# A change to a kernel

A Trainium2 kernel in Tile. Each change is traced through the code before it is run; then its result is given, and at the end why.

## The inputs

From the reference program:

~~~python
kernel_name = 'mk_adj_preln_d4_adj_64_105c52'
~~~

The reference program's inputs, by name, type and shape:

~~~text
x: float32 [3327, 64]
adj: float32 [3327, 3327]
L0_gnn_att_W: float32 [128, 1]
L0_gnn_att_b: float32 [1]
L1_gnn_weight: float32 [64, 64]
L1_gnn_bias: float32 [64]
L2_gnn_W_gat: float32 [64, 64]
L2_gnn_a_gat: float32 [128, 1]
L2_gnn_w_ih_e: float32 [192, 128]
L2_gnn_w_hh_e: float32 [192, 64]
L2_gnn_b_ih_e: float32 [192]
L2_gnn_b_hh_e: float32 [192]
L2_gnn_w_ih_n: float32 [192, 64]
L2_gnn_w_hh_n: float32 [192, 64]
L2_gnn_b_ih_n: float32 [192]
L2_gnn_b_hh_n: float32 [192]
L3_gnn_r: float32 [1]
L3_gnn_w_att: float32 [128, 1]
L3_gnn_b_att: float32 [1]
~~~

## The kernel

This version passes the check below. Parts that the changes do not touch are left out, as marked.

~~~python
import math
from contextlib import ExitStack
import concourse.bass as bass
import concourse.tile as tile
from concourse import mybir
from concourse.masks import make_identity
from concourse._compat import with_exitstack
F32 = mybir.dt.float32
BF = mybir.dt.bfloat16
F8 = mybir.dt.float8e4
AF = mybir.ActivationFunctionType
OP = mybir.AluOpType
AX = mybir.AxisListType
PSUM = bass.MemoryType.PSUM
N = 3327
P = 128
T = 26
NP = T * P
D = 64
BK = 416
LN2 = math.log(2.0)
MIN_NORM = 1e-15
CLIP = 1.0 - 1e-7
LN_EPS = 1e-5
G0, G1, G2, G3 = -0.3851200397, -1.4315723663, 0.0289761757, 1.8129648238
X2_MIN = 22.0
ARTANH_CLIP = 0.5 * math.log((2.0 - 2.0 ** -23) * 2.0 ** 23)
@with_exitstack
def tile_gnn4(ctx: ExitStack, tc: tile.TileContext, x, adjT, att0, b0, w1, bias1, w_gat, a_gat,
              wih_e, whh_e, bih_e, bhh_e, wih_n, whh_n, bih_n, bhh_n, r3, att3, b3, out):
    nc = tc.nc
    V, G, A, PE = nc.vector, nc.gpsimd, nc.scalar, nc.tensor
    const = ctx.enter_context(tc.tile_pool(name="const", bufs=1))
    ident = const.tile([P, P], F32, name="ident")
    make_identity(nc, ident)
    offdiag = const.tile([P, P], F32, name="offdiag")
    V.tensor_scalar(offdiag, ident, -1.0, 1.0, op0=OP.mult, op1=OP.add)
    ones_bf = const.tile([P, P], BF, name="ones_bf")
    V.memset(ones_bf, 1.0)
    def column(value, name):
        t = const.tile([P, 1], F32, name=name)
        V.memset(t, value)
        return t
    one_c = column(1.0, "one_c")
    tiny_c = column(1e-19, "tiny_c")
    nodes = const.tile([P, T], F32, name="nodes")
    V.memset(nodes, 1.0)
    G.affine_select(out=nodes, in_=nodes, pattern=[[-P, T]], compare_op=OP.is_gt, fill=0.0,
                    base=N, channel_multiplier=-1)
    k_c = column(1.0 - 2.0 * G1, "k_c")
    shift_c = column(G2 - G1, "shift_c")
    X = const.tile([P, T, D], F32, name="X")
    X2 = X.rearrange("p (h t) d -> p h t d", h=2)
    dcol = const.tile([P, T], F32, name="dcol")
# ... lines 55 to 57 left out
    diag = const.tile([P, NP], BF, name="diag")
    G.tensor_tensor(diag.rearrange("p (t i) -> p t i", t=T), ident[:, None, :].to_broadcast([P, T, P]),
                    dcol[:, :, None].to_broadcast([P, T, P]), op=OP.mult)
    def wide(t, n=D):
        return t[:, :, None].to_broadcast([P, T, n])
    def bcast_rows(dram, n=1):
        return bass.AP(tensor=dram.tensor, offset=dram.offset, ap=[[0, P], [1, n]])
    def sqrt_(pool, src, name):
        s0 = pool.tile(list(src.shape), F32, name=name)
        rc = pool.tile(list(src.shape), F32, name=name + "_r")
        A.activation(s0, src, AF.Sqrt)
        V.reciprocal(rc, s0)
        V.tensor_mul(rc, rc, src)
        V.tensor_add(s0, s0, rc)
        V.tensor_scalar(s0, s0, 0.5, None, op0=OP.mult)
        return s0
    def norm_relu(pool, h, dst=None):
        s = pool.tile([P, T], F32, name="ln_s")
        V.reduce_sum(s, X, axis=AX.X)
        V.tensor_scalar(s, s, 1.0 / D, None, op0=OP.mult)
        V.tensor_sub(h, X, wide(s))
        sq = pool.tile([P, T, D], F32, name="ln_sq")
        V.tensor_mul(sq, h, h)
        v = pool.tile([P, T], F32, name="ln_v")
        V.reduce_sum(v, sq, axis=AX.X)
        V.tensor_scalar(v, v, 1.0 / D, LN_EPS, op0=OP.mult, op1=OP.add)
        sd = sqrt_(pool, v, "ln_sd")
        V.reciprocal(sd, sd)
        V.tensor_mul(h, h, wide(sd))
        if dst is not None:
            h = h.rearrange("p (o k) d -> p o k d", o=2)
        V.tensor_scalar(h if dst is None else dst, h, 0.0, None, op0=OP.max)
    def to_columns(psum, dst, src, rows, post=None):
        for t0 in range(0, T, 4):
            n = min(4, T - t0)
            pt = psum.tile([P, 4 * P], F32, name="pt")
            for k in range(n):
                PE.transpose(pt[:rows, k * P:(k + 1) * P], src[:, t0 + k, :], ident)
            A.activation(dst[:, t0 * P:(t0 + n) * P], pt[:rows, :n * P], AF.Copy)
    def to_rows(psum, src, rows, use):
        per = 512 // rows
        for t0 in range(0, T, per):
            n = min(per, T - t0)
            pt = psum.tile([P, 512], F32, name="pt")
            for k in range(n):
                PE.transpose(pt[:, k * rows:(k + 1) * rows], src[:, (t0 + k) * P:(t0 + k + 1) * P],
                             ident[:rows, :rows])
            use(t0, n, pt[:, :n * rows].rearrange("p (t d) -> p t d", d=rows))
    def split3(pool, src, name):
        shape = list(src.shape)
        rest = pool.tile(shape, F32, name=name + "_rest")
        parts = []
        for k in range(3):
            part = pool.tile(shape, BF, name=f"{name}_{k}")
            V.tensor_copy(part, src if k == 0 else rest)
            if k < 2:
                V.tensor_sub(rest, src if k == 0 else rest, part)
            parts.append(part)
        return parts
    def drop_diagonal(a, b, c0, w):
        lo, hi = max(b * P, c0), min((b + 1) * P, c0 + w)
        if lo < hi:
            s = a[:, lo - c0:hi - c0]
            G.tensor_tensor(s, s, offdiag[:, lo - b * P:hi - b * P], op=OP.mult,
                            **({"saturate": False} if a.dtype == F8 else {}))
    def move(tp, hs, x2, m, s, q, r, min_norm2, um, maxn2, isqc):
        def dot(a, b_, name):
            prod = tp.tile([P, T, D], F32, name="prod", bufs=2)
            V.tensor_mul(prod, a, b_)
            o = tp.tile([P, T], F32, name=name)
            V.reduce_sum(o, prod, axis=AX.X)
            return o
        def axpby(a, xx, b_, yy, name):
            o = tp.tile([P, T, D], F32, name=name)
            o2 = tp.tile([P, T, D], F32, name="prod", bufs=2)
            V.tensor_mul(o, xx, wide(a))
            V.tensor_mul(o2, yy, wide(b_))
            V.tensor_add(o, o, o2)
            return o
        ca = dot(hs, m, "ca")
        V.scalar_tensor_tensor(ca, ca, 2.0, s, op0=OP.mult, op1=OP.subtract)
        if q is not None:
            V.tensor_sub(ca, ca, q)
        bx = tp.tile([P, T], F32, name="bx")
        V.tensor_scalar(bx, x2, -1.0, 1.0, op0=OP.mult, op1=OP.add)
        vv = axpby(ca, hs, bx, m, "vv")
        f = tp.tile([P, T], F32, name="f")
        V.tensor_scalar(f, bx, MIN_NORM, None, op0=OP.max)
        th = tp.tile([P, T], F32, name="th")
        if r is None:
            V.tensor_mul(vv, vv, wide(f))
            p2 = dot(vv, vv, "p2")
            by = tp.tile([P, T], F32, name="by")
            V.tensor_scalar(by, p2, -1.0, 1.0, op0=OP.mult, op1=OP.add)
            g = tp.tile([P, T], F32, name="g")
            V.tensor_scalar(g, by, MIN_NORM, None, op0=OP.max)
            V.reciprocal(g, g)
            t = tp.tile([P, T], F32, name="t")
# ... lines 156 to 163 left out
            second = tp.tile([P, T, D], F32, name="second")
# ... lines 165 to 179 left out
        V.tensor_scalar(xy, xy, 2.0, 1.0, op0=OP.mult, op1=OP.add)
        a1 = tp.tile([P, T], F32, name="a1")
# ... lines 182 to 185 left out
        V.tensor_scalar(y2, y2, MIN_NORM, None, op0=OP.max)
# ... lines 187 to 189 left out
        V.tensor_scalar(n2, n2, maxn2, None, op0=OP.max)
# ... lines 191 to 197 left out
    def hyperbolic_series(att, b_att, r, min_norm, min_norm2, ok, masks=None):
        W = 512
        NF = 12
        with ExitStack() as st:
            pers = st.enter_context(tc.tile_pool(name="hs", bufs=1))
            rows = pers.tile([P, T, D + 1], F32, name="rows")
            hs = pers.tile([P, T, D], F32, name="hs")
            x2 = pers.tile([P, T], F32, name="x2")
            ia = pers.tile([P, T], F32, name="ia")
            XT = pers.tile([P, NP], F32, name="XT")
            ET = pers.tile([D, NP], BF, name="ET")
            FT = pers.tile([D, NP], BF, name="FT")
            pick = pers.tile([NF, P], BF, name="pick")
            right = pers.tile([P, T], F32, name="right")
            M = pers.tile([P, T, D + 1], F32, name="M")
            root = pers.tile([P, T], F32, name="root")
            maxn2 = pers.tile([P, 1], F32, name="maxn2")
            um = pers.tile([P, 1], F32, name="um")
            isqc = pers.tile([P, 1], F32, name="isqc")
            with tc.tile_pool(name="hsp", bufs=1) as tp, tc.tile_pool(name="hsps", bufs=2, space=PSUM) as ps:
                wlr = tp.tile([P, 2, D], F32, name="wlr")
                nc.sync.dma_start(wlr, bcast_rows(att, 2 * D).rearrange("p (k d) -> p k d", k=2))
                bcol = tp.tile([P, 1], F32, name="bcol")
                nc.scalar.dma_start(bcol, bcast_rows(b_att))
                E = tp.tile([P, T, D], F32, name="E")
                F = tp.tile([P, T, D], F32, name="F")
                G.memset(E, 0.0)
                G.memset(F, 0.0)
                pick32 = tp.tile([NF, P], F32, name="pick32")
# ... lines 227 to 230 left out
                def both(t, k, n):
                    return t.rearrange("p t (g c) -> p t g c", g=2)[:, :, :, k:k + n]
                def twice(t):
                    return t[:, :, None, :].to_broadcast([P, T, 2, t.shape[-1]])
                def parts3(x_, name):
                    o = tp.tile([P, T, 3], F32, name=name)
                    lo = tp.tile([P, T], F32, name=name + "_r")
                    pb = tp.tile([P, T], BF, name=name + "_b")
                    for k in range(3):
                        V.tensor_copy(pb, x_ if k == 0 else lo)
                        V.tensor_copy(o[:, :, k], pb)
                        if k < 2:
                            V.tensor_sub(lo, x_ if k == 0 else lo, o[:, :, k])
                    return o
                H = tp.tile([P, T, D], F32, name="H")
                norm_relu(tp, H)
                sq = tp.tile([P, T, D], F32, name="ln_sq")
# ... lines 248 to 253 left out
                else:
                    cc = tp.tile([P, 1], F32, name="cc")
# ... lines 256 to 264 left out
                good = tp.tile([P, T], F32, name="good")
# ... lines 266 to 269 left out
                ia2 = tp.tile([P, T], F32, name="ia2")
# ... lines 271 to 274 left out
                for t0 in range(0, T, 4):
                    n = min(4, T - t0)
                    pt = ps.tile([P, 4 * P], F32, name="pt")
# ... lines 278 to 293 left out
                z = tp.tile([P, T], F32, name="z")
                V.reciprocal(z, root)
                V.tensor_scalar(z, z, ARTANH_CLIP, None, op0=OP.mult)
                left = tp.tile([P, T], F32, name="left")
                for k, o in ((0, left), (1, right)):
                    sq = tp.tile([P, T, D], F32, name="ln_sq")
# ... lines 300 to 307 left out
            with tc.tile_pool(name="hsw", bufs=2) as wk, tc.tile_pool(name="hsps", bufs=3, space=PSUM) as ps, \
                    tc.tile_pool(name="hsacc", bufs=2, space=PSUM) as pa, \
# ... lines 310 to 312 left out
                K = len(tiles)
                acc, leftB, adjs, sigs, Ls, ys, later = {}, {}, {}, {}, {}, {}, {}
                def load(k):
                    c0, n, b2 = tiles[k]
                    adjs[k] = wk.tile([P, 2, W], F32, name="adj", bufs=4)[:, :, :n]
                    nc.sync.dma_start(adjs[k], adjT[2 * b2 * P:(2 * b2 + 2) * P, c0:c0 + n]
                                      .rearrange("(s p) i -> p s i", p=P))
                def left_of(k):
                    c0, n, b2 = tiles[k]
                    acc[c0] = pa.tile([P, W], F32, name="acc")
                    PE.matmul(acc[c0][:, :n], pick, FT[:NF, c0:c0 + n], start=True, stop=True)
                    leftB[c0] = wk.tile([P, W], F32, name="leftB")
                    V.tensor_copy(leftB[c0][:, :n], acc[c0][:, :n])
                def sigmoid(k):
                    c0, n, b2 = tiles[k]
                    sig = sigs[k] = wk.tile([P, 2, W], F32, name="sig", bufs=5)[:, :, :n]
# ... lines 329 to 338 left out
                def products(k):
                    c0, n, b2 = tiles[k]
                    L = Ls[k] = ps.tile([P, 2, W], F32, name="L")[:, :, :n]
                    blocks = [slice((2 * b2 + s) * P, (2 * b2 + s + 1) * P) for s in range(2)]
                    for s in range(2):
                        q = slice(s * D, (s + 1) * D)
                        PE.matmul(L[:, s, :], XT[q, blocks[s]], XT[q, c0:c0 + n], start=True, stop=False)
                    for s in range(2):
                        e = slice(s * 32, s * 32 + 9)
                        PE.matmul(L[:, s, :], ET[e, blocks[s]], FT[e, c0:c0 + n], start=False, stop=True)
                def square(k):
                    c0, n, b2 = tiles[k]
                    ys[k] = wk.tile([P, 2, W], F32, name="y")[:, :, :n]
                    A.activation(ys[k], Ls[k], AF.Square, scale=-0.5, bias=shift_c)
                def weights(k):
                    L, y, sig = Ls.pop(k), ys.pop(k), sigs[k]
                    V.scalar_tensor_tensor(L, y, G3, L, op0=OP.add, op1=OP.mult)
                    V.tensor_mul(sig, L, sig)
                def sums(k):
                    c0, n, b2 = tiles[k]
                    w = sigs.pop(k)
                    for s in range(2):
                        b = 2 * b2 + s
                        PE.matmul(acc[c0][:D + 1, :n], rows[:, b, :], w[:, s, :], start=b == 0, stop=b == T - 1)
                    if b2 == T // 2 - 1:
                        later[k + 2] = lambda: out_of(k, c0, n)
                def out_of(k, c0, n):
                    a = wk.tile([D + 1, W], F32, name="sum")
                    A.activation(a[:, :n], acc[c0][:D + 1, :n], AF.Copy)
                    later[k + 4] = lambda: back(k, c0, n, a)
                def back(k, c0, n, a):
                    for i in range(n // P):
                        PE.transpose(acc[c0][:, i * (D + 1):(i + 1) * (D + 1)], a[:, i * P:(i + 1) * P],
                                     ident[:D + 1, :D + 1])
                    later[k + 5] = lambda: to_m(c0, n)
                def to_m(c0, n):
                    t0, nt = c0 // P, n // P
                    A.activation(M[:, t0:t0 + nt, :], acc[c0][:, :nt * (D + 1)].rearrange(
                        "p (t d) -> p t d", d=D + 1), AF.Copy)
# ... lines 378 to 397 left out
            with tc.tile_pool(name="hse", bufs=1) as tp:
                def new(name):
                    return tp.tile([P, T], F32, name=name)
                def mul(name, a, b):
                    o = new(name)
                    V.tensor_mul(o, a, b)
                    return o
                def dot(a, b, name):
                    prod = tp.tile([P, T, D], F32, name="prod", bufs=2)
                    V.tensor_mul(prod, a, b)
                    o = new(name)
                    V.reduce_sum(o, prod, axis=AX.X)
                    return o
# ... lines 411 to 497 left out
                for a, b in ((hs, ah), (Mx, am)):
                    prod = tp.tile([P, T, D], F32, name="prod", bufs=2)
                    V.tensor_mul(prod, a, wide(b))
                    V.tensor_add(X, X, prod)
    def hyperbolic(att, b_att, r, min_norm, min_norm2):
        W = 2 * BK
        with ExitStack() as st:
            pers = st.enter_context(tc.tile_pool(name="hy", bufs=1))
            rows = pers.tile([P, T, D + 2], F32, name="rows")
            LdT = pers.tile([D + 2, NP], F32, name="LdT")
            L2T = pers.tile([D + 2, NP], F32, name="L2T")
            RT = pers.tile([D + 2, NP], F32, name="RT")
            leftB = pers.tile([P, NP], F32, name="leftB")
            accT = pers.tile([D + 2, NP], F32, name="accT")
            right = pers.tile([P, T], F32, name="right")
            floor = pers.tile([P, 1], F32, name="floor")
            um = pers.tile([P, 1], F32, name="um")
            maxn2 = pers.tile([P, 1], F32, name="maxn2")
            lns = pers.tile([P, 1], F32, name="lns")
            lnb = pers.tile([P, 1], F32, name="lnb")
# ... lines 518 to 520 left out
            with tc.tile_pool(name="hyp", bufs=1) as tp, tc.tile_pool(name="hyps", bufs=2, space=PSUM) as ps:
                w_l = tp.tile([D, 1], F32, name="w_l")
                w_r = tp.tile([D, 1], F32, name="w_r")
                nc.sync.dma_start(w_l, att[:D])
                nc.sync.dma_start(w_r, att[D:])
                bcol = tp.tile([P, 1], F32, name="bcol")
                nc.scalar.dma_start(bcol, bcast_rows(b_att))
                w_lb = tp.tile([D, P], F32, name="w_lb")
                V.tensor_copy(w_lb, w_l.to_broadcast([D, P]))
                H = tp.tile([P, T, D], F32, name="H")
                norm_relu(tp, H)
                sq = tp.tile([P, T, D], F32, name="sq")
# ... lines 533 to 541 left out
                else:
                    cc = tp.tile([P, 1], F32, name="cc")
# ... lines 544 to 547 left out
                    isqc = pers.tile([P, 1], F32, name="isqc")
# ... lines 549 to 560 left out
                rows2 = tp.tile([P, T, D + 2], F32, name="rows2")
# ... lines 562 to 564 left out
                z = tp.tile([P, T], F32, name="z")
                V.tensor_scalar(z, x2, floor, None, op0=OP.max)
                z = sqrt_(tp, z, "zs")
                zc = tp.tile([P, T], F32, name="zc")
                v = tp.tile([P, T], F32, name="zv")
                lu = tp.tile([P, T], F32, name="zlu")
                lv = tp.tile([P, T], F32, name="zlv")
# ... lines 572 to 581 left out
                xt = tp.tile([P, T, D], F32, name="xt")
# ... lines 583 to 585 left out
                sc = tp.tile([D + 2, 1], F32, name="sc")
# ... lines 587 to 589 left out
                xtT = tp.tile([D, NP], F32, name="xtT")
                to_columns(ps, xtT, xt, D)
                for k in range(NP // BK):
                    pl = ps.tile([P, BK], F32, name="pl")
                    PE.matmul(pl, w_lb, xtT[:, k * BK:(k + 1) * BK], start=True, stop=True)
                    V.tensor_copy(leftB[:, k * BK:(k + 1) * BK], pl)
                pr = ps.tile([P, T], F32, name="pr")
# ... lines 597 to 599 left out
            with tc.tile_pool(name="hyadj", bufs=3) as ap, tc.tile_pool(name="hyw", bufs=2) as wk, \
                    tc.tile_pool(name="hyps", bufs=3, space=PSUM) as ps, \
                    tc.tile_pool(name="hyacc", bufs=1, space=PSUM) as pa, \
                    tc.manual_schedule(engines={mybir.EngineType.Activation}):
                for c in range(NP // W):
                    c0 = c * W
                    acc = [pa.tile([D + 2, BK], F32, name=f"acc{h}") for h in range(2)]
                    for b2 in range(T // 2):
                        adj = ap.tile([P, 2, W], F32, name="adj")
                        nc.sync.dma_start(adj, adjT[2 * b2 * P:(2 * b2 + 2) * P, c0:c0 + W]
                                          .rearrange("(s p) i -> p s i", p=P))
                        sig = wk.tile([P, 2, W], F32, name="sig")
# ... lines 612 to 619 left out
                        for s in range(2):
                            b = 2 * b2 + s
                            dm = wk.tile([P, W], F32, name="dm")
                            df = wk.tile([P, W], F32, name="df")
                            for h in range(2):
                                cs = slice(c0 + h * BK, c0 + (h + 1) * BK)
                                hc = slice(h * BK, (h + 1) * BK)
                                den = ps.tile([P, BK], F32, name="den")
                                PE.matmul(den, LdT[:, b * P:(b + 1) * P], RT[:, cs], start=True, stop=True)
                                dd = ps.tile([P, BK], F32, name="dd")
# ... lines 630 to 633 left out
                            p = wk.tile([P, W], F32, name="p")
                            G.tensor_tensor(p, dm, df, op=OP.mult)
                            y = wk.tile([P, W], F32, name="y")
                            A.activation(y, p, AF.Ln, bias=tiny_c, scale=lns)
                            A.activation(y, y, AF.Exp, bias=lnb, scale=-0.5)
                            q = wk.tile([P, W], F32, name="q")
# ... lines 640 to 642 left out
                            z = wk.tile([P, W], F32, name="z")
                            V.tensor_mul(z, df, y)
                            V.tensor_scalar(z, z, -0.5, CLIP, op0=OP.mult, op1=OP.min)
                            v = wk.tile([P, W], F32, name="v")
# ... lines 647 to 649 left out
                        for s, (y, z, v) in enumerate(pair):
                            b = 2 * b2 + s
                            lu = wk.tile([P, W], F32, name="lu")
                            lv = wk.tile([P, W], F32, name="lv")
# ... lines 654 to 660 left out
                            w = wk.tile([P, W], F32, name="w")
# ... lines 662 to 667 left out
            with tc.tile_pool(name="hye", bufs=1) as tp, tc.tile_pool(name="hyps", bufs=2, space=PSUM) as ps:
                M = tp.tile([P, T, D + 2], F32, name="M")
# ... lines 670 to 672 left out
    def decay_sum():
        W = 4 * BK
        K = 128.0
        with ExitStack() as st:
            pers = st.enter_context(tc.tile_pool(name="dc", bufs=1))
            outT = pers.tile([D, NP], F32, name="outT")
            after = pers.tile([P, P], BF, name="after")
            ebias = pers.tile([P, 1], F32, name="ebias")
            V.memset(ebias, -K * LN2)
            bias = pers.tile([D, 1], F32, name="bias")
            nc.scalar.dma_start(bias, bias1)
            with tc.tile_pool(name="dcp", bufs=1) as tp, tc.tile_pool(name="dcps", bufs=2, space=PSUM) as ps:
                tri = tp.tile([P, P], F32, name="tri")
# ... lines 686 to 689 left out
                wt = tp.tile([D, D], F32, name="wt")
                nc.sync.dma_start(wt, w1)
                H = tp.tile([P, T, D], F32, name="H")
                norm_relu(tp, H)
                hT = tp.tile([D, NP], F32, name="hT")
                to_columns(ps, hT, H, D)
                sup = tp.tile([P, T, D], F32, name="sup")
                for t0 in range(0, T, 8):
                    n = min(8, T - t0)
                    pp = ps.tile([P, 8, D], F32, name="pp")
# ... lines 700 to 704 left out
            with tc.tile_pool(name="dcadj", bufs=4) as ap, tc.tile_pool(name="dcw", bufs=3) as wk, \
                    tc.tile_pool(name="dcps", bufs=2, space=PSUM) as ps, \
                    tc.tile_pool(name="dcacc", bufs=1, space=PSUM) as pa:
                for c in range(NP // W):
                    c0 = c * W
                    acc = [pa.tile([D, BK], F32, name=f"acc{h}") for h in range(4)]
                    S = None
                    for b in range(T - 1, -1, -1):
                        adj = ap.tile([P, W], F32, name="adj")
                        nc.sync.dma_start(adj, adjT[b * P:(b + 1) * P, c0:c0 + W])
                        mask = wk.tile([P, W], BF, name="mask")
                        V.tensor_scalar(mask, adj, 0.0, None, op0=OP.not_equal)
                        for g in range(2):
                            rk = ps.tile([P, 2, 512], F32, name="rk")
# ... lines 719 to 723 left out
                            e = wk.tile([P, 2, BK], F32, name="e")
                            A.activation(e, rk[:, :, :BK], AF.Exp, scale=-LN2, bias=ebias)
                            w = wk.tile([P, 2, BK], BF, name="w")
# ... lines 727 to 731 left out
                        if b:
                            S2 = wk.tile([P, W], BF, name="S")
# ... lines 734 to 737 left out
                            S = S2
                    for h in range(4):
                        A.activation(outT[:, c0 + h * BK:c0 + (h + 1) * BK], acc[h], AF.Identity, bias=bias)
            with tc.tile_pool(name="dcps", bufs=2, space=PSUM) as ps:
                to_rows(ps, outT, D, lambda t0, n, src: V.tensor_add(
                    X[:, t0:t0 + n, :], X[:, t0:t0 + n, :], src))
    def signed_gat():
        W = 2 * BK
        with ExitStack() as st:
            pers = st.enter_context(tc.tile_pool(name="gt", bufs=1))
            H = pers.tile([P, T, D], F32, name="H")
            hT = pers.tile([D, NP], F32, name="hT")
            ns = pers.tile([P, NP], F32, name="ns")
            cnt = pers.tile([P, NP], F32, name="cnt")
            val = pers.tile([P, NP], F32, name="val")
            bd = pers.tile([P, P], F32, name="bd")
            wpm = pers.tile([P, D], F32, name="wpm")
            a12 = pers.tile([P, P], F32, name="a12")
            swap = pers.tile([P, P], F32, name="swap")
# ... lines 757 to 762 left out
            acol = pers.tile([P, 2], F32, name="acol")
# ... lines 764 to 771 left out
            for k, wi, wh, bi, bh, rows_ in (("e", wih_e, whh_e, bih_e, bhh_e, 2 * D),
                                             ("n", wih_n, whh_n, bih_n, bhh_n, D)):
                wit = pers.tile([rows_, 3 * D], F32, name="wi" + k)
                wht = pers.tile([D, 3 * D], F32, name="wh" + k)
                bit = pers.tile([D, 3], F32, name="bi" + k)
                bht = pers.tile([D, 3], F32, name="bh" + k)
                brz = pers.tile([D, 3], F32, name="bs" + k)
# ... lines 779 to 784 left out
            with tc.tile_pool(name="gtp", bufs=1) as tp, tc.tile_pool(name="gtps", bufs=2, space=PSUM) as ps:
# ... lines 786 to 788 left out
            with tc.tile_pool(name="gtadj", bufs=3) as ap, tc.tile_pool(name="gtw", bufs=3) as wk, \
                    tc.tile_pool(name="gtacc", bufs=1, space=PSUM) as pa:
                for c in range(NP // W):
                    c0 = c * W
                    pn, pc, pv = ([pa.tile([P, BK], F32, name=f"{n}{h}") for h in range(2)]
                                  for n in ("pn", "pc", "pv"))
                    for b in range(T):
                        adj = ap.tile([P, W], F32, name="adj")
# ... lines 797 to 799 left out
                        for k, (op, sign) in enumerate(((OP.is_gt, 1.0), (OP.is_lt, -1.0))):
                            mk = wk.tile([P, W], BF, name=f"mask{k}")
                            V.tensor_scalar(mk, adj, 0.0, None, op0=op)
                            masks.append(mk)
                            vl = wk.tile([P, W], F32, name=f"value{k}")
# ... lines 805 to 821 left out
            esT = pers.tile([D, NP], F32, name="esT")
            oT = pers.tile([D, NP], F32, name="oT")
            with tc.tile_pool(name="gte", bufs=2) as tp, tc.tile_pool(name="gtps", bufs=1, space=PSUM) as ps:
                for k in range(NP // BK):
                    cs = slice(k * BK, (k + 1) * BK)
                    def mm(lhsT, rhs, name, rows_=P):
                        o = ps.tile([rows_, BK], F32, name=name)
                        PE.matmul(o, lhsT, rhs, start=True, stop=True)
                        t = tp.tile([rows_, BK], F32, name=name + "_s")
                        A.activation(t, o, AF.Copy)
                        return t
# ... lines 833 to 837 left out
                    for e, cn in ((e1, c1), (e2, c2)):
                        V.scalar_tensor_tensor(e, e, 0.2, e, op0=OP.mult, op1=OP.max)
                        none = tp.tile([P, BK], F32, name="none")
                        V.tensor_scalar(none, cn, 0.5, -9000000000000000.0, op0=OP.is_lt, op1=OP.mult)
                        V.tensor_add(e, e, none)
                    mx = tp.tile([P, BK], F32, name="mx")
# ... lines 844 to 854 left out
                    po = ps.tile([D, BK], F32, name="po")
                    PE.matmul(po, wpm, e1, start=True, stop=True)
                    A.activation(esT[:, cs], po, AF.Copy)
            with tc.tile_pool(name="gte", bufs=2) as tp, tc.tile_pool(name="gtps", bufs=2, space=PSUM) as ps:
                for k in range(NP // BK):
                    cs = slice(k * BK, (k + 1) * BK)
                    outs = []
                    for g, xin in (("e", ns[:, cs]), ("n", esT[:, cs])):
# ... lines 863 to 865 left out
                        for i, nm in enumerate(("pr", "pz")):
                            pg = ps.tile([D, BK], F32, name=nm)
                            PE.matmul(pg, wit[:, i * D:(i + 1) * D], xin, start=True, stop=False)
                            PE.matmul(pg, wht[:, i * D:(i + 1) * D], hc, start=False, stop=True)
                            sg = tp.tile([D, BK], F32, name="s" + nm)
                            A.activation(sg, pg, AF.Sigmoid, bias=brz[:, i:i + 1])
                            gate.append(sg)
                        pi = ps.tile([D, BK], F32, name="pi")
                        PE.matmul(pi, wit[:, 2 * D:], xin, start=True, stop=True)
                        ph = ps.tile([D, BK], F32, name="ph")
                        PE.matmul(ph, wht[:, 2 * D:], hc, start=True, stop=True)
                        nn = tp.tile([D, BK], F32, name="nn")
# ... lines 878 to 880 left out
                        o = tp.tile([D, BK], F32, name="o" + g)
# ... lines 882 to 886 left out
            with tc.tile_pool(name="gte", bufs=2) as tp, tc.tile_pool(name="gtps", bufs=2, space=PSUM) as ps:
                def use(t0, n, src):
                    o = tp.tile([P, 8, D], F32, name="o")
                    V.tensor_mul(o[:, :n, :], src, dcol[:, t0:t0 + n, None].to_broadcast([P, n, D]))
                    V.tensor_add(X[:, t0:t0 + n, :], X[:, t0:t0 + n, :], o[:, :n, :])
                to_rows(ps, oT, D, use)
    def to_pairs(psum, dst, src):
        for t0 in range(0, T // 2, 4):
            n = min(4, T // 2 - t0)
            pt = psum.tile([P, 4 * P], F32, name="pt")
            for k in range(n):
                t = t0 + k
                PE.transpose(pt[:, k * P:(k + 1) * P], src[:, t, :, :].rearrange("p o d -> p (o d)"), ident)
            A.activation(dst[:, t0 * P:(t0 + n) * P], pt[:, :n * P], AF.Copy)
    def from_pairs(psum, src, use, w=None):
        for t0 in range(0, T // 2, 4):
            n = min(4, T // 2 - t0)
            pt = psum.tile([P, 4, 2, D], F32, name="pt")
            for k in range(n):
                cs = slice((t0 + k) * P, (t0 + k + 1) * P)
                if w is None:
                    PE.transpose(pt[:, k, :, :], src[:, cs], ident)
                else:
                    PE.matmul(pt[:, k, :, :], src[:, cs], w, start=True, stop=True)
            use(t0, n, pt[:, :n, :, :].rearrange("p t h d -> p h t d"))
    CW = NP // 4
    LATE = range(3, 2 * T, 4)
    def quarters(k):
        c, b = k // T, T - 1 - k % T
        return adjT[b * P:(b + 1) * P, :].rearrange("p (o s i) -> p o s i", o=2, s=2)[:, :, c, :]
    def zeros_and_ones(same, adj, count):
        V.scalar_tensor_tensor(same, adj, 1.0, adj, op0=OP.is_equal, op1=OP.is_equal, accum_out=count)
    def gru_weights(pool):
        wg = pool.tile([P, P], F32, name="wg")
# ... lines 921 to 924 left out
        for wi, wh, bi, bh in ((wih_e, whh_e, bih_e, bhh_e), (wih_n, whh_n, bih_n, bhh_n)):
            g = len(gru)
            wt = pool.tile([P, 6, P], F32, name=f"gw{g}")
            G.memset(wt, 0.0)
            bt = pool.tile([P, 6], F32, name=f"gb{g}")
            brz = pool.tile([P, 3], F32, name=f"gs{g}")
# ... lines 931 to 939 left out
    def plain_decay(masks, zo, deg):
        K = 200.0
        steps = [(c, b) for c in range(2) for b in range(T - 1, -1, -1)]
        with ExitStack() as st:
            pers = st.enter_context(tc.tile_pool(name="pd", bufs=1))
            wk = st.enter_context(tc.tile_pool(name="pdw", bufs=3))
            outP = pers.tile([P, NP // 2], F32, name="outP")
            after = pers.tile([P, P], BF, name="after")
            rest = pers.tile([P, P], BF, name="rest")
            ebias = pers.tile([P, 1], F32, name="ebias")
            V.memset(ebias, -K * LN2)
            wt = pers.tile([P, P], F32, name="wt")
# ... lines 952 to 954 left out
            bias = pers.tile([P, D], F32, name="bias")
            nc.scalar.dma_start(bias, bcast_rows(bias1, D))
            adjs = {}
            def load(k):
                adjs[k] = wk.tile([P, 2, CW], F32, name="adj", bufs=4)
                nc.sync.dma_start(adjs[k], quarters(k))
            for k in range(4):
                load(k)
            with tc.tile_pool(name="pdp", bufs=1) as tp:
                tri = tp.tile([P, P], F32, name="tri")
                V.memset(tri, 1.0)
                G.affine_select(out=tri, in_=tri, pattern=[[-1, P]], compare_op=OP.is_gt, fill=0.0,
                                base=0, channel_multiplier=1)
                V.scalar_tensor_tensor(after, ident, -K, tri, op0=OP.mult, op1=OP.add)
                V.tensor_scalar(rest, after, -1.0, 1.0, op0=OP.mult, op1=OP.add)
                H = tp.tile([P, T, D], F32, name="H")
                norm_relu(tp, H)
                parts = split3(pers, H, "h3")
                G.tensor_tensor(X, X, bias[:, None, :].to_broadcast([P, T, D]), op=OP.add)
            with tc.tile_pool(name="pdacc", bufs=1, space=PSUM) as pa, tc.manual_schedule(
                    engines={mybir.EngineType.Activation, mybir.EngineType.DVE, mybir.EngineType.PE}):
# ... lines 976 to 978 left out
                def cols(k, o, h):
                    c, b = steps[k]
                    m = masks[b // 2].rearrange("p q (o s i) -> p q o s i", o=2, s=2)[:, b % 2, o, c, :]
                    return m[:, h * BK:(h + 1) * BK]
                def make_mask(k):
                    c, b = steps[k]
                    adj = adjs.pop(k)
                    mask = masks[b // 2].rearrange("p q (o s i) -> p q o s i", o=2, s=2)[:, b % 2, :, c, :]
                    V.tensor_scalar(mask, adj, 1.0, None, op0=OP.is_equal, saturate=False)
                    if k not in LATE:
                        same = wk.tile([P, 2, CW], BF, name="same", bufs=1)
                        zeros_and_ones(same, adj, zo[:, k:k + 1])
                def counts(k, o, w):
                    for h in range(2):
                        PE.matmul(cnt[o][:, h, :BK], w, cols(k, o, h), start=w is after and steps[k][1] == T - 1,
                                  stop=True, skip_group_check=True)
                def weights(k, o):
                    if o == 0:
                        ws[k] = wk.tile([P, 2, 2, BK], BF, name="w")
                    A.activation(ws[k][:, o, :, :], cnt[o][:, :, :BK], AF.Exp, scale=-LN2, bias=ebias)
                def sums(k):
                    c, b = steps[k]
                    w = ws.pop(k)
                    if b == T - 1:
                        for h in range(2):
                            acc[h] = pa.tile([P, BK], F32, name=f"acc{h}", bufs=2)
                    for h in range(2):
                        for i in range(3):
                            for o in range(2):
                                PE.matmul(acc[h][o * D:(o + 1) * D, :], parts[i][:, b, :], w[:, o, h, :],
                                          start=b == T - 1 and i == 0, stop=b == 0 and i == 2)
                def degrees(c, o):
                    q = slice(o * D, (o + 1) * D)
                    A.activation(deg[q, c * CW:(c + 1) * CW].rearrange("p (h i) -> p h i", h=2),
                                 cnt[o][q, :, :BK], AF.Copy)
                def out_of(c):
                    for h in range(2):
                        A.activation(outP[:, c * CW + h * BK:c * CW + (h + 1) * BK], acc[h], AF.Copy)
                K_ = len(steps)
                for o in range(2):
                    cnt[o] = pa.tile([P, 2, 512], F32, name=f"cnt{o}")
                for k in range(-2, K_ + 1):
                    c, b = steps[min(max(k, 0), K_ - 1)]
                    if 0 <= k < K_:
                        counts(k, 0, after)
                        weights(k, 0)
# ... lines 1025 to 1031 left out
                    if 0 <= k - 1 < K_:
                        sums(k - 1)
                        if steps[k - 1][1] == 0:
                            out_of(steps[k - 1][0])
                    if 0 <= k < K_:
                        counts(k, 0, rest)
                        if b == 0:
                            degrees(c, 0)
                    if 0 <= k + 2 < K_:
                        make_mask(k + 2)
                        if k + 6 < K_:
                            load(k + 6)
                for b in range(T):
                    drop_diagonal(masks[b // 2][:, b % 2, :], b, 0, NP)
            with tc.tile_pool(name="pdps", bufs=2, space=PSUM) as ps:
                from_pairs(ps, outP, lambda t0, n, src: V.tensor_add(
                    X2[:, :, t0:t0 + n, :], X2[:, :, t0:t0 + n, :], src), wt)
    def plain_gat(masks, zo, deg, wg, gru):
        HP = NP // 2
        C = HP // BK
        C2 = T // 2
        with ExitStack() as st:
            pers = st.enter_context(tc.tile_pool(name="pg", bufs=1))
            H = pers.tile([P, T // 2, 2, D], F32, name="H")
            hP = pers.tile([P, HP], F32, name="hP")
            xs = [pers.tile([P, HP], F32, name=f"x{i}") for i in range(2)]
            oP = pers.tile([P, HP], F32, name="oP")
            with tc.tile_pool(name="pgp", bufs=1) as tp, tc.tile_pool(name="pgps", bufs=2, space=PSUM) as ps:
                norm_relu(tp, tp.tile([P, T, D], F32, name="hn"), H.rearrange("p k o d -> p o k d"))
                to_pairs(ps, hP, H)
                parts = split3(pers, H, "h3")
            with tc.tile_pool(name="pgacc", bufs=1, space=PSUM) as pa, tc.tile_pool(name="pgl", bufs=2) as wk:
                late = []
                for k in LATE:
                    late.append(wk.tile([P, 2, CW], F32, name="adj"))
                    nc.sync.dma_start(late[-1], quarters(k))
                few = wk.tile([P, HP], BF, name="few", bufs=1)
                V.tensor_scalar(few, deg, 100.0, None, op0=OP.is_le)
                V.reduce_sum(zo[:, 2 * T:2 * T + 1], few, axis=AX.X)
                acc = [pa.tile([P, BK], F32, name=f"acc{k}") for k in range(C)]
                for k in range(C):
                    cs = slice(k * BK, (k + 1) * BK)
                    dg = pa.tile([P, BK], F32, name="dg", bufs=2)
                    for o in range(2):
                        PE.matmul(dg[o * D:(o + 1) * D, :], ones_bf[:, :D],
                                  diag[:, o * HP + k * BK:o * HP + (k + 1) * BK], start=True, stop=True)
                    V.tensor_sub(deg[:, cs], deg[:, cs], dg)
                    V.tensor_scalar(deg[:, cs], deg[:, cs], 1.0, None, op0=OP.max)
                    V.reciprocal(deg[:, cs], deg[:, cs])
                for b in range(T):
                    mask = masks[b // 2][:, b % 2, :]
                    for i, w in enumerate([p[:, b % C2, b // C2, :] for p in parts]):
                        for k in range(C):
                            for o in range(2):
                                PE.matmul(acc[k][o * D:(o + 1) * D, :], w,
                                          mask[:, o * HP + k * BK:o * HP + (k + 1) * BK],
                                          start=b == 0 and i == 0, stop=b == T - 1 and i == 2)
                    if b % 2 == 1 and b // 2 < len(LATE):
                        same = wk.tile([P, 2, CW], BF, name="same", bufs=1)
                        zeros_and_ones(same, late[b // 2], zo[:, LATE[b // 2]:LATE[b // 2] + 1])
                for k in range(C):
                    A.activation(xs[0][:, k * BK:(k + 1) * BK], acc[k], AF.Copy)
            with tc.tile_pool(name="pge", bufs=2) as tp, tc.tile_pool(name="pgps", bufs=2, space=PSUM) as ps:
                for k in range(C):
                    cs = slice(k * BK, (k + 1) * BK)
                    V.tensor_mul(deg[:, cs], deg[:, cs], xs[0][:, cs])
                    pe = ps.tile([P, BK], F32, name="pr")
                    PE.matmul(pe, wg, deg[:, cs], start=True, stop=True)
                    A.activation(xs[1][:, cs], pe, AF.Copy)
                for g in range(2):
                    wt, bt, brz = gru[g]
                    for k in range(C):
# ... lines 1104 to 1106 left out
                        for i, nm in enumerate(("pr", "pz")):
                            pg = ps.tile([P, BK], F32, name=nm)
                            PE.matmul(pg, wt[:, 3 + i, :], h_, start=True, stop=False)
                            PE.matmul(pg, wt[:, i, :], x_, start=False, stop=True)
                            sg = tp.tile([P, BK], F32, name="s" + nm)
                            A.activation(sg, pg, AF.Sigmoid, bias=brz[:, i:i + 1])
                            gate.append(sg)
                        ph = ps.tile([P, BK], F32, name="ph")
                        PE.matmul(ph, wt[:, 5, :], h_, start=True, stop=True)
                        pi = ps.tile([P, BK], F32, name="pi")
                        PE.matmul(pi, wt[:, 2, :], x_, start=True, stop=True)
                        nn = tp.tile([P, BK], F32, name="nn")
# ... lines 1119 to 1121 left out
                        o = tp.tile([P, BK], F32, name="o")
# ... lines 1123 to 1129 left out
            with tc.tile_pool(name="pge", bufs=2) as tp, tc.tile_pool(name="pgps", bufs=2, space=PSUM) as ps:
                d2 = dcol.rearrange("p (h t) -> p h t", h=2)
                def use(t0, n, src):
                    o = tp.tile([P, 2, 4, D], F32, name="o")
                    V.tensor_mul(o[:, :, :n, :], src, d2[:, :, t0:t0 + n, None].to_broadcast([P, 2, n, D]))
                    V.tensor_add(X2[:, :, t0:t0 + n, :], X2[:, :, t0:t0 + n, :], o[:, :, :n, :])
                from_pairs(ps, oP, use)
    def load():
        nc.sync.dma_start(X, x.rearrange("(t p) d -> p t d", p=P))
    def store():
        nc.sync.dma_start(out.rearrange("(t p) d -> p t d", p=P), X)
    ok = const.tile([P, 3], F32, name="ok")
    load()
    hyperbolic_series(att0, b0, None, 1e-15, 1e-30, ok[:, 0:1])
    with tc.tile_pool(name="masks", bufs=1) as mp:
        masks = [mp.tile([P, 2, NP], F8, name=f"mask{k}") for k in range(T // 2)]
        with tc.tile_pool(name="middle", bufs=1) as pool:
            zo = pool.tile([P, 2 * T + 1], F32, name="zo")
            deg = pool.tile([P, NP // 2], F32, name="deg")
# ... lines 1149 to 1155 left out
    bad = const.tile([1, 1], F32, name="bad")
    badi = const.tile([1, 1], mybir.dt.int32, name="badi")
    with tc.tile_pool(name="okps", bufs=1, space=PSUM) as ps:
        po = ps.tile([1, 3], F32, name="po")
        PE.matmul(po, one_c, ok, start=True, stop=True)
        V.reduce_sum(bad, po, axis=AX.X)
    V.tensor_scalar(bad, bad, 2.0 * N + P, None, op0=OP.not_equal)
    V.tensor_copy(badi, bad)
    with tc.If(nc.values_load(badi, min_val=0, max_val=1,
                              skip_runtime_bounds_check_because="the outcome of a comparison") > 0):
# ... lines 1166 to 1171 left out
def kernel(x, adj, L0_gnn_att_W, L0_gnn_att_b, L1_gnn_weight, L1_gnn_bias, L2_gnn_W_gat, L2_gnn_a_gat,
# ... lines 1173 to 1177 left out
    def arr(a):
        return np.asarray(a)
# ... lines 1180 to 1183 left out
    def bias3(b):
        return arr(b).reshape(3, D).T
# ... lines 1186 to 1193 left out
    for i, a in enumerate(given):
        a = np.ascontiguousarray(a)
        arrays[f"in_{i}"] = a
        args.append(nc.dram_tensor(f"in_{i}", a.shape, mybir.dt.from_np(a.dtype), kind="ExternalInput").ap())
    args.append(nc.dram_tensor("out_0", (NP, D), F32, kind="ExternalOutput").ap())
# ... lines 1199 to 1203 left out
~~~

## The check

Each version is built for the chip and then run in the instruction-level simulator with its race detector on. The run must end, and the outputs must be finite and agree with the reference within bounds. A version can fail by a data race, a semaphore race, a deadlock, NaN or inf, wrong values, a read of memory that it has not written, or a refusal by the build. The simulator fills memory that was never written with NaN and refuses most reads of bytes that still belong to an earlier tile. Tile gives a tile its slot at its first write; tiles of one tag take their slots in the order in which the code first writes them, while other ready work may be reordered; a deadlock over slots is found when the kernel is built.

## Change 1, to the kernel above

~~~diff
--- before.py
+++ after.py
@@ -43,6 +43,7 @@
         return t
     one_c = column(1.0, "one_c")
     tiny_c = column(1e-19, "tiny_c")
+    spare = const.tile([P, 1], F32, name="spare")
     nodes = const.tile([P, T], F32, name="nodes")
     V.memset(nodes, 1.0)
     G.affine_select(out=nodes, in_=nodes, pattern=[[-P, T]], compare_op=OP.is_gt, fill=0.0,
@@ -71,6 +72,8 @@
         V.tensor_add(s0, s0, rc)
         V.tensor_scalar(s0, s0, 0.5, None, op0=OP.mult)
         return s0
+    def table_of(f):
+        A.activation(spare, one_c, f)
     def norm_relu(pool, h, dst=None):
         s = pool.tile([P, T], F32, name="ln_s")
         V.reduce_sum(s, X, axis=AX.X)
@@ -960,19 +963,16 @@
                 nc.sync.dma_start(adjs[k], quarters(k))
             for k in range(4):
                 load(k)
-            with tc.tile_pool(name="pdp", bufs=1) as tp:
+            with tc.tile_pool(name="pdc", bufs=1) as tp:
                 tri = tp.tile([P, P], F32, name="tri")
                 V.memset(tri, 1.0)
                 G.affine_select(out=tri, in_=tri, pattern=[[-1, P]], compare_op=OP.is_gt, fill=0.0,
                                 base=0, channel_multiplier=1)
                 V.scalar_tensor_tensor(after, ident, -K, tri, op0=OP.mult, op1=OP.add)
                 V.tensor_scalar(rest, after, -1.0, 1.0, op0=OP.mult, op1=OP.add)
-                H = tp.tile([P, T, D], F32, name="H")
-                norm_relu(tp, H)
-                parts = split3(pers, H, "h3")
-                G.tensor_tensor(X, X, bias[:, None, :].to_broadcast([P, T, D]), op=OP.add)
             with tc.tile_pool(name="pdacc", bufs=1, space=PSUM) as pa, tc.manual_schedule(
-                    engines={mybir.EngineType.Activation, mybir.EngineType.DVE, mybir.EngineType.PE}):
+                    engines={mybir.EngineType.Activation, mybir.EngineType.DVE, mybir.EngineType.PE,
+                             mybir.EngineType.Pool}):
                 cnt = {}
                 acc = {}
                 ws = {}
@@ -1015,9 +1015,16 @@
                     for h in range(2):
                         A.activation(outP[:, c * CW + h * BK:c * CW + (h + 1) * BK], acc[h], AF.Copy)
                 K_ = len(steps)
+                make_mask(0)
+                make_mask(1)
+                with tc.tile_pool(name="pdp", bufs=1) as tp:
+                    H = tp.tile([P, T, D], F32, name="H")
+                    norm_relu(tp, H)
+                    table_of(AF.Exp)
+                    parts = split3(pers, H, "h3")
                 for o in range(2):
                     cnt[o] = pa.tile([P, 2, 512], F32, name=f"cnt{o}")
-                for k in range(-2, K_ + 1):
+                for k in range(K_ + 2):
                     c, b = steps[min(max(k, 0), K_ - 1)]
                     if 0 <= k < K_:
                         counts(k, 0, after)
@@ -1037,12 +1044,16 @@
                         counts(k, 0, rest)
                         if b == 0:
                             degrees(c, 0)
-                    if 0 <= k + 2 < K_:
+                    if k + 2 < K_:
                         make_mask(k + 2)
-                        if k + 6 < K_:
-                            load(k + 6)
-                for b in range(T):
-                    drop_diagonal(masks[b // 2][:, b % 2, :], b, 0, NP)
+                        if k + 4 < K_:
+                            load(k + 4)
+                    if k == T // 2:
+                        G.tensor_tensor(X, X, bias[:, None, :].to_broadcast([P, T, D]), op=OP.add)
+                    if k - 2 >= T:
+                        b = steps[k - 2][1]
+                        drop_diagonal(masks[b // 2][:, b % 2, :], b, 0, NP)
+                table_of(AF.Sqrt)
             with tc.tile_pool(name="pdps", bufs=2, space=PSUM) as ps:
                 from_pairs(ps, outP, lambda t0, n, src: V.tensor_add(
                     X2[:, :, t0:t0 + n, :], X2[:, :, t0:t0 + n, :], src), wt)
@@ -1065,30 +1076,33 @@
                 for k in LATE:
                     late.append(wk.tile([P, 2, CW], F32, name="adj"))
                     nc.sync.dma_start(late[-1], quarters(k))
-                few = wk.tile([P, HP], BF, name="few", bufs=1)
-                V.tensor_scalar(few, deg, 100.0, None, op0=OP.is_le)
-                V.reduce_sum(zo[:, 2 * T:2 * T + 1], few, axis=AX.X)
                 acc = [pa.tile([P, BK], F32, name=f"acc{k}") for k in range(C)]
+                dg = [pa.tile([P, BK], F32, name=f"dg{k}") for k in range(C)]
                 for k in range(C):
-                    cs = slice(k * BK, (k + 1) * BK)
-                    dg = pa.tile([P, BK], F32, name="dg", bufs=2)
                     for o in range(2):
-                        PE.matmul(dg[o * D:(o + 1) * D, :], ones_bf[:, :D],
+                        PE.matmul(dg[k][o * D:(o + 1) * D, :], ones_bf[:, :D],
                                   diag[:, o * HP + k * BK:o * HP + (k + 1) * BK], start=True, stop=True)
-                    V.tensor_sub(deg[:, cs], deg[:, cs], dg)
-                    V.tensor_scalar(deg[:, cs], deg[:, cs], 1.0, None, op0=OP.max)
-                    V.reciprocal(deg[:, cs], deg[:, cs])
-                for b in range(T):
+                for b in range(T - 1, -1, -1):
                     mask = masks[b // 2][:, b % 2, :]
                     for i, w in enumerate([p[:, b % C2, b // C2, :] for p in parts]):
                         for k in range(C):
                             for o in range(2):
                                 PE.matmul(acc[k][o * D:(o + 1) * D, :], w,
                                           mask[:, o * HP + k * BK:o * HP + (k + 1) * BK],
-                                          start=b == 0 and i == 0, stop=b == T - 1 and i == 2)
-                    if b % 2 == 1 and b // 2 < len(LATE):
+                                          start=b == T - 1 and i == 0, stop=b == 0 and i == 2)
+                    if b == T - 4:
+                        few = wk.tile([P, HP], BF, name="few", bufs=1)
+                        V.tensor_scalar(few, deg, 100.0, None, op0=OP.is_le)
+                        V.reduce_sum(zo[:, 2 * T:2 * T + 1], few, axis=AX.X)
+                        for k in range(C):
+                            cs = slice(k * BK, (k + 1) * BK)
+                            V.tensor_sub(deg[:, cs], deg[:, cs], dg[k])
+                            V.tensor_scalar(deg[:, cs], deg[:, cs], 1.0, None, op0=OP.max)
+                            V.reciprocal(deg[:, cs], deg[:, cs])
+                    if b % 2 == 0:
                         same = wk.tile([P, 2, CW], BF, name="same", bufs=1)
-                        zeros_and_ones(same, late[b // 2], zo[:, LATE[b // 2]:LATE[b // 2] + 1])
+                        k = LATE[(T - 1 - b) // 2]
+                        zeros_and_ones(same, late.pop(0), zo[:, k:k + 1])
                 for k in range(C):
                     A.activation(xs[0][:, k * BK:(k + 1) * BK], acc[k], AF.Copy)
             with tc.tile_pool(name="pge", bufs=2) as tp, tc.tile_pool(name="pgps", bufs=2, space=PSUM) as ps:
~~~

### Trace

1. The hunks in order.
 - `spare`: new const tile, [128,1] F32.
 - `table_of(f)`: one ScalarE activation, `one_c` to `spare`.
 - plain_decay, SBUF pool `pdp` renamed `pdc`; `H`, `norm_relu`, `split3` and the bias add leave it; `EngineType.Pool` joins `manual_schedule`.
 - `make_mask(0)`, `make_mask(1)`, a new inner pool `pdp` with the norm, `table_of(AF.Exp)` and the split; loop range becomes `range(K_ + 2)`.
 - Loop end: `load(k + 4)` under `k + 2 < K_`, bias add at k = 13, `drop_diagonal` for step k-2, then `table_of(AF.Sqrt)`.
 - plain_gat: `dg` becomes four tiles (`dg0`..`dg3`), the b loop runs downward, the `few`/`deg` work moves to b = 22, late counts run on even b with `late.pop(0)`.

2. `spare`: `A.activation(spare, one_c, f)` writes the whole tile on ScalarE; `one_c` was filled by `V.memset(t, value)` in `column`. Nothing reads `spare`, so no unwritten bytes are exposed. The two writes are both on ScalarE, whose queue the Trainium skill's PSUM page calls strict FIFO, and Tile tracks the write-after-write as well. The functions give exp(1) and sqrt(1), both finite. Growth is one small column, so no space sum is called for there.

3. Masks and loads. Could `adjs.pop(k)` miss a key, or a slot wait close a circle? `load(0..3)` fill the 4 `adj` slots. `make_mask(0)` and `make_mask(1)` pop 0 and 1. Trip k = 0: `make_mask(2)`, `load(4)`, which takes slot 0, whose reader is the earlier `make_mask(0)`. k = 1: mask 3, load 5. k = 2: mask 4, loaded at k = 0. k = 25: mask 27, load 29. k = 47: mask 49, load 51. k = 48: mask 50, no load. k = 49: mask 51, loaded at k = 47. At k = 50 the guard is false. Every step is loaded once and popped once, and each load waits only on an earlier mask.
 `same` has one slot: masks 0 and 1 both use it, both times on VectorE and in program order, so the second write waits only for an instruction already ahead of it.

4. Counts and weights. Trip k = 0: `counts(0, 0, after)` reads the mask of step 0, made before the loop. At k = 26, `counts(26, 0, after)` has b = 25 and `start` true; `degrees(0, 0)` copied `cnt[0]` at k = 25, so the copy is earlier in program order. `w` has 3 slots; `sums(k - 1)` pops one per trip, so the write for k needs the slot whose `sums(k - 3)` ran at trip k-2. The added trip k = 53 fails `0 <= k < K_` (52) and `0 <= k - 1 < K_` (52), so no matmul in a printed branch runs. Lines 1025 to 1031 are left out; the old loop already reached k = 52 there, and what they do at 53 is not shown.

5. The norm inside the manual region. VectorE order: masks 0 and 1, mean and variance, then the ScalarE sqrt, then reciprocal, multiply, max, split. The ScalarE order is sqrt, then the Exp table touch, then later Exp. Each cross-engine wait points to something earlier in the text. `parts` come from `pers`, written before the first `sums(0)` at k = 1. The tile `H` is read by `split3` before `pdp` closes.
 Does `pdp` reuse the bytes of `tri` from `pdc`? Possibly; the last reader of `tri` is the `scalar_tensor_tensor` that makes `after`, which precedes in program order and needs nothing from the loop, so its release cannot be blocked.

6. Space while `pdp` is open, in bytes per partition. `masks` 13 x 2 x 3328 = 86528; X and `diag` 13312; `deg` 6656; the gate weights about 6.2 K plus `wg` 512; `pd`: outP 6656, h3_rest 6656, three parts 9984, small tiles about 1.3 K; `pdw`: adj 26624, w 9984, same 3328; `pdp`: H and ln_sq 13312 plus small columns. With about 2 K of const columns the total is near 194,000 of about 212,800 usable. The margin is well over 5 KiB. PSUM: `cnt0` and `cnt1` take 2 banks each, `acc0` and `acc1` one bank each with bufs 2, 8 banks; the norm adds none.

7. The bias add on X. `G.tensor_tensor(X, X, bias...)` at k = 13 is SBUF only, legal for GpSimd. Would the norm see the biased X? `V.reduce_sum(s, X)` and `V.tensor_sub(h, X, ...)` precede it in the text, so Tile's write-after-read wait holds it back. The next X access is the `X2` add in `from_pairs`, later in the text. `bias` is filled by its DMA before the loop. The old code also added after the norm, so values agree.

8. `drop_diagonal`. Condition `k - 2 >= T`: k = 28 gives step 26, b = 25; k = 40 gives step 38, b = 13; k = 53 gives step 51, b = 0. All 26 blocks are treated once. Could a mask quarter be overwritten after its diagonal is dropped, or counted after it? For block b, the c = 0 quarters are written at step 25-b and the c = 1 quarters at step 51-b = k-2, whose mask is made at trip k-4. In the printed branches the counts for that step occur at trip k-2, so the zeroing comes after. The reassigned `b` sits at the end of the trip, and the next trip sets it anew. If left-out lines touched step k-1 at trip k, it would be another mask block. The Pool order is bias add, then drops, each waiting on earlier work: no circle.

9. plain_gat PSUM. C = 1664 / 416 = 4, so `acc` uses 4 banks and `dg` 4: exactly 8. The `pgps` pool closes before `pgacc` opens. Tiles are 1664 bytes and padded to a bank each, so VectorE reading `dg[k]` at b = 22 shares no bank with running matmuls on `acc`.

10. Accumulation with reversed b. First trip b = 25, i = 0: `start` true for o = 0 and o = 1. These write partitions 0-63 and 64-127; the Trainium skill's PSUM page says a first matmul clears bits only in the quadrants it writes, so o = 1 does not clear o = 0. Middle b = 13: no flags. Last b = 0, i = 2: `stop`. The index `masks[b // 2][:, b % 2, :]` and the weight `p[:, b % C2, b // C2, :]` still pair by b, so the sum differs only in fp32 order.

11. `few` and `deg`. At b = 22 `few` reads raw `deg` before the subtraction in text order, as the count requires; each `deg[:, cs]` is then reduced by `dg[k]`, clamped and inverted once. The subtract has one PSUM input. The consumer `V.tensor_mul(deg...)` in `pge` is later. All 26 trips pass 22 exactly once.

12. Late counts. Even b: 24, 22, ..., 0 is 13 trips. Index (25-24)//2 = 0, (25-12)//2 = 6, (25-0)//2 = 12; LATE holds 3, 7, ..., 51, 13 entries. `late.pop(0)` returns them in the same order, so tile and `zo` column match. `adj` has 2 slots: the third DMA waits for the read at b = 24, which waits for no later DMA. The inner `k` loops finish before `k = LATE[...]`, so the shadowing is harmless.

13. Weighing. No printed line leads to a missing wait, an unwritten read, a space overflow or a changed value. The riskiest new access is the GpSimd zeroing of mask diagonals while the loop still runs; it is closed by `b = steps[k - 2][1]`, which targets a block whose second pass is already made and counted. The remaining risk lies in the unseen lines at k = 53 and the builder's treatment of Pool in the manual region. The forecast is that the version passes.

Verdict before the run: it passes the check (chance of passing: 83 in 100).

### Result

The version passed the check. It also gave the right result on a Trainium2 chip.

## Why change 1 passed

A near version deadlocked:

~~~text
DeadlockException: Deadlock detected!
Tile adj_3824 (needed by I-3825, InstDMACopy from kernel.py::1078) is waiting for a slot of tag 'adj' (without tag= or offset=, a tile's tag is its name) of pool 'pgl' (bufs=2); all of that tag's slots are held by adj_3820, adj_3822.
Tile pr_4599 (needed by I-4600, InstMatmult from kernel.py::1122) is waiting for a slot of tag 'pr' (without tag= or offset=, a tile's tag is its name) of pool 'pgps' (bufs=2); all of that tag's slots are held by pr_4555, pr_4577.
[cut]
~~~

From that version to this one:

~~~diff
--- before.py
+++ after.py
@@ -1100,7 +1100,8 @@
                             V.tensor_scalar(deg[:, cs], deg[:, cs], 1.0, None, op0=OP.max)
                             V.reciprocal(deg[:, cs], deg[:, cs])
-                    if b % 2 == 1 and b // 2 < len(LATE):
+                    if b % 2 == 0:
                         same = wk.tile([P, 2, CW], BF, name="same", bufs=1)
-                        zeros_and_ones(same, late[b // 2], zo[:, LATE[b // 2]:LATE[b // 2] + 1])
+                        k = LATE[(T - 1 - b) // 2]
+                        zeros_and_ones(same, late.pop(0), zo[:, k:k + 1])
                 for k in range(C):
                     A.activation(xs[0][:, k * BK:(k + 1) * BK], acc[k], AF.Copy)
~~~

The easiest place to break was the late count in `plain_gat`. `late` holds 13 `adj` tiles in a pool with `bufs=2`, loaded in the order of `LATE`. The third load needs a slot that the first or second tile holds, so one of these must be read before any reader that waits for the third tile or a later one.

The passing lines do that: with b falling from 25, `if b % 2 == 0` fires at 24, 22, ..., 0, and `late.pop(0)` takes tiles 0 to 12 in load order. `LATE[(T - 1 - b) // 2]` gives the matching column.

The near version kept `late[b // 2]`. At b = 25 it read `late[12]` first, and `late[0]` only at b = 1. All these readers write `same`, one slot, first written in code order, so the reader of `late[0]` stood behind the reader of `late[12]`. That tile needed slots which `late[0]` and `late[1]` held. The message agrees: `adj_3824` waits in `pgl`, with both slots held by `adj_3820` and `adj_3822`, which match the third, first and second loads. The `pr_4599` wait is likely downstream; the message does not name that link.

The deciding rule is the stated one on first-write order and slots, applied to this code. The kernel before the change was safe because its b rose, so `late[b // 2]` was also in load order.

The trace in hindsight. The forecast was right. Step 12 decided it: 13 trips, indices 0, 6 and 12 at b = 24, 12 and 0, and "The third DMA waits for the read at b = 24", which is the order that the near version lost. It did not mention that these readers all write tiles of the tag `same`, first written in code order, which makes that order binding.



Steps 4 and 8 left lines 1025 to 1031 open, and step 13 named trip k = 53 and Pool under `manual_schedule`. The passing run shows that neither broke this version under the check, and the chip run gave the right result as well.

To carry over. When a loop over prefetched tiles is reversed, compare the order in which the tiles are read with the order in which they are loaded, counting the slots of the loaded tag and checking whether the readers first write tiles of one tag.
